# A change to a kernel

A Trainium2 kernel in raw Bass. Each change is traced through the code before it is run; then its result is given, and at the end why.

## The kernel

This version passes the check below. Parts that the changes do not touch are left out, as marked.

~~~python
from collections import namedtuple
from contextlib import ExitStack
import concourse.bass as bass
from concourse import mybir
F32 = mybir.dt.float32
F32R = mybir.dt.float32r
BF16 = mybir.dt.bfloat16
I32 = mybir.dt.int32
U32 = mybir.dt.uint32
ALU = mybir.AluOpType
ACT = mybir.ActivationFunctionType
AX = mybir.AxisListType
P = 128
HEADS = 16
EPS = 1e-5
def due(n):
    return not isinstance(n, int) or n > 0
def at(step, i, count, first=0):
    if first <= i < count:
        step(i)
def build(nc, x, ctx_in, wqT, bq, wkT, bk, wvT, bv, woT, bo, gateT, ebias, w1, w2, w3, out):
    B, S, D = x.shape
    K = ctx_in.shape[1]
    DH = D // HEADS
    E, _, HID = w1.shape
    T = B * S
    SCALE = float(DH) ** -0.5
    QUADS, PAIRS, HALVES = B // 4, B // 2, 2 * B
    HC = (HID + P - 1) // P
    CHUNK = [min(P, HID - c * P) for c in range(HC)]
    EARLY = QUADS * 3 // 4
    PART = EARLY, QUADS - EARLY
    T_OF = [4 * S * n for n in PART]
# ... lines 34 to 39 stand in the diff
    VW = 32
    B_Q = HEADS
    assert S == P and D == P and HEADS == 16 and DH == 8 and B % 4 == 0
    xs_dram = [nc.dram_tensor(f"expert_rows{i}", [E * n + SPARE, ROW], F32, kind="Internal").ap()
               for i, n in enumerate(CAP)]
    qk_dram = nc.dram_tensor("head_rows", [2, P, 4 * P + 4 * K], F32, kind="Internal").ap()
# ... lines 46 to 51 stand in the diff
        def ps(name, shape, dt=F32):
            return stack.enter_context(nc.psum_tensor(name, shape, dt))
        names = iter(range(10 ** 6))
        def sem(name):
            return stack.enter_context(nc.semaphore(name))
        wq_s, wk_s, wv_s, wo_s = (sb(n, [P, D]) for n in ("wq_s", "wk_s", "wv_s", "wo_s"))
        gate_s = sb("gate_s", [P, E])
        bq_s, bk_s, bqs_s = sb("bq_s", [P, 1]), sb("bk_s", [P, 1]), sb("bqs_s", [P, 1])
        bv_s, bo_b, bo_sum, eb_b = sb("bv_s", [P, 1]), sb("bo_b", [P, D]), sb("bo_sum", [P, D]), sb("eb_b", [P, E])
# ... lines 61 to 64 left out
        ident = sb("ident", [P, P])
        before = sb("before", [P, P], BF16)
# ... lines 67 to 81 left out
        qs, ks = sb("qs", [P, 3, 4, 2, 2, P], F32R), sb("ks", [P, 3, 4, 2 * K], F32R)
        v1 = sb("v1", [P, 8 * HEADS * VW])
# ... lines 84 to 86 left out
        rden, on, onT = sb("rden", [P, 16, 2]), sb("on", [P, 2, D]), sb("onT", [P, 2 * P])
        xn2, xn2T = sb("xn2", [P, 2, 4, D]), sb("xn2T", [P, 4 * P])
        lmax, ex, esum, rsum = sb("lmax", [P, 4]), sb("ex", [P, 4, E]), sb("esum", [P, 4]), sb("rsum", [P, 4])
        prb, biased = sb("prb", [P, 4, E]), sb("biased", [P, 4, E])
        top, topi = sb("top", [P, 4, 8]), sb("topi", [P, 4, 8], U32)
        chosen = sb("chosen", [P, 2, 5, 2, E], BF16)
        gate_w, gates = sb("gate_w", [P, 4, 2, E]), sb("gates", [P, 2, 4, 2])
        row_of = sb("row_of", [P, 2, 5, E])
# ... lines 95 to 112 stand in the diff
        free += 2 * HID
        hidT = v1[:, free:free + 2 * HC * P].rearrange("p (h c t) -> p h c t", h=2, c=HC)
# ... lines 115 to 122 stand in the diff
        hT_b, y_b = m_a, u_b
        def xT_b(t):
            return score_b[:, 1, t * P:t * P + P] if t < 2 else turned_b[:, 1, 0:P] if t == 2 else m_c[:, 0:P]
        weights, ffn_weights, consts = sem("weights"), sem("ffn_weights"), sem("consts")
        late_weights, cleared_q, cleared_v = sem("late_weights"), sem("cleared_q"), sem("cleared_v")
        ready, bo_p, bo_ready = (sem(n) for n in ("ready", "bo_p", "bo_ready"))
        spare_r, linked = sem("spare_r"), sem("linked")
        weights_h, weights_l = sem("weights_h"), sem("weights_l")
        piece_in = [sem(f"piece_in{n}") for n in range(2)]
        ATTENTION = ("stats1 var1 eps1 mean1 rstd1 shift1 xn xbo T T_e qk qh ql kh kl v v_e S max mT nm_e ST exp PV "
                     "U back rden on onT onT_e O x2 stats2 var2 eps2 mean2 rstd2 shift2 xn2 xn2T xn2T_e logits "
                     "lmax lsub ex esum rsum prb biased top topi chosen gate_w gates pos row_of place_w places "
                     "rows placed").split()
        c = namedtuple("Attention", ATTENTION)(*[sem("a_" + n) for n in ATTENTION])
        x_in, c_in = [sem(f"x_in{n}") for n in range(3)], [sem(f"c_in{n}") for n in range(3)]
        qk_out, nm_out, nm_in = sem("qk_out"), sem("nm_out"), sem("nm_in")
# ... lines 139 to 148 stand in the diff
        block = stack.enter_context(nc.Block())
        N_WEIGHTS, N_LATE, N_CONSTS, N_READY = 7, 5, 18, 3
        PIECES = 2 * E
        STACK_Q, STACK_K = 16 * 6, 16 * 3
# ... lines 153 to 156 left out
        def tile(step, t):
            if 0 <= t < NT:
                step(t, t % 4)
# ... lines 160 to 164 left out
        def settled(eng):
            eng.nop(nofuse=True)
        @block.sync
        def _(eng):
# ... lines 169 to 184 left out
            def stack_q(p):
                eng.wait_ge(qk_out, 16 * (p + 1))
                if due(4 * p - 8): eng.wait_ge(c.ST, 4 * p - 8)
# ... lines 188 to 193 left out
            def stack_k(p):
                eng.wait_ge(qk_out, 16 * (p + 1))
                eng.wait_ge(consts, N_CONSTS)
                if due(4 * p - 8): eng.wait_ge(c.ST, 4 * p - 8)
# ... lines 198 to 205 left out
            def stack_maxima(p):
                eng.wait_ge(nm_out, 16 * (p + 1))
                if due(4 * p - 8): eng.wait_ge(c.ST, 4 * p - 8)
# ... lines 209 to 216 left out
            for dst, src in ((wq_s, wqT), (wk_s, wkT), (wv_s, wvT)):
                eng.dma_start(dst[:, :], src).then_inc(weights, 16)
# ... lines 219 to 225 left out
            for dst, src in ((bo_b, bo), (eb_b, ebias)):
                n = src.shape[0]
                eng.dma_start(dst[:, :], src.rearrange("(a n) -> a n", a=1).broadcast_to((P, n))).then_inc(late_weights, 16)
            def later(n):
# ... lines 230 to 234 left out
                if 5 <= n < 5 + E - 1:
                    if n == 5:
                        eng.wait_ge(pad_rows, 2)
                    for i in range(2):
                        r = E * CAP[i] + (n - 5) * P
                        eng.dma_start(xs_dram[i][r:r + P, :], padding[:, :]).then_inc(spare_r, 16)
            for n in range(-6, QUADS + 6):
# ... lines 242 to 255 left out
                at(load_piece, n + 3, QUADS)
                later(n)
            end_rows = [eng.alloc_register(f"end_row{e}") for e in range(E)]
            def pad_ends(i):
                eng.wait_ge(ended, i + 1)
                eng.load(end_rows, ends[0:1, i, :])
# ... lines 262 to 281 stand in the diff
            def y_load(n):
                q, i = n % YB, n >= EARLY
                if n < YB: eng.wait_ge(c.ST, HALVES)
                if due(n - YB + 1): eng.wait_ge(total, n - YB + 1)
                first = (n - EARLY * i) * LG
# ... lines 287 to 303 stand in the diff
        @block.gpsimd
        def _(eng):
            made = [0]
            def const(ins):
                ins.then_inc(consts, 1)
                made[0] += 1
                eng.wait_ge(consts, made[0])
            const(eng.memset(minus_half[:, :], -0.5))
            const(eng.memset(ident[:, :], 0.0))
            const(eng.affine_select(out=ident[:, :], in_=ident[:, :], compare_op=ALU.not_equal, fill=1.0,
                                    base=0, pattern=[[-1, P]], channel_multiplier=1))
            const(eng.memset(before[:, :], 1.0))
            const(eng.affine_select(out=before[:, :], in_=before[:, :], compare_op=ALU.is_gt, fill=0.0,
                                    base=0, pattern=[[1, P]], channel_multiplier=-1))
            const(eng.memset(ones[:, :], 1.0))
            const(eng.iota(iota_e[:, :], [[1, E]], base=0, channel_multiplier=0,
                           allow_small_or_imprecise_dtypes=True))
            for i in range(2):
                const(eng.iota(region_less[:, i, :], [[CAP[i], E]], base=1 - P, channel_multiplier=0,
                               allow_small_or_imprecise_dtypes=True))
            const(eng.memset(upto_e[:, :, :], 1.0))
            const(eng.affine_select(out=upto_e[:, :, :], in_=upto_e[:, :, :], compare_op=ALU.is_ge, fill=0.0,
                                    base=0, pattern=[[1, E], [-1, E]], channel_multiplier=0))
            for i, dst in enumerate((row_of[:, 1, 4, :], second_row[:, :])):
# ... lines 328 to 334 stand in the diff
            assert made[0] == N_CONSTS
            eng.memset(padding[:, 0:D], 0.0).then_inc(pad_rows, 1)
            eng.memset(padding[:, D:ROW].bitcast(I32), NOWHERE).then_inc(pad_rows, 1)
            def clear_values(p):
                part = v1[:, p * 2 * HEADS * VW:(p + 1) * 2 * HEADS * VW]
                eng.memset(part, 0.0).then_inc(cleared_v, 1)
                eng.wait_ge(cleared_v, 2 * p + 1)
                settled(eng)
                eng.memset(part.rearrange("p (n w) -> p n w", w=VW)[:, :, DH:DH + 1], 1.0).then_inc(cleared_v, 1)
            def rstd(m, var, used, eps, mean, rstd_, shift, mv, ve, mn, rs, sh):
                def run(n):
# ... lines 346 to 349 left out
                    eng.tensor_scalar(ve[:, h, :], mv[:, h, :, 1], EPS, None, ALU.add).then_inc(eps, 1)
                    eng.tensor_scalar(mn[:, h, :], mv[:, h, :, 0], -1.0, None, ALU.mult).then_inc(mean, 1)
# ... lines 352 to 357 left out
                    eng.tensor_tensor(sh[:, h, :], mn[:, h, :], rs[:, h, :], ALU.mult).then_inc(shift, 1)
                return run
            def keep_input(p):
# ... lines 361 to 364 left out
                eng.tensor_tensor(x2[:, 2 * p:2 * p + 2, :], x_s[:, p % 3, :].rearrange("p (b d) -> p b d", b=2),
                                  bo_sum[:, :].unsqueeze(1).broadcast_to((P, 2, D)), ALU.add).then_inc(c.xbo, 1)
            def gated_rows(b):
# ... lines 368 to 372 left out
                eng.tensor_tensor(rows[:, h, :, 0:D], xn2[:, n % 2, u:u + 1, :].broadcast_to((P, 2, D)),
                                  gates[:, n % 2, u, :].unsqueeze(2).broadcast_to((P, 2, D)), ALU.mult).then_inc(c.rows, 1)
# ... lines 375 to 391 left out
            rstd2 = rstd(4, c.var2, c.xn2, c.eps2, c.mean2, c.rstd2, c.shift2, mv2, ve2, mn2, rs2, sh2)
            for n in range(-6, QUADS - 2):
# ... lines 394 to 397 left out
                at(scatter, 4 * n - 4, B)
                at(scatter, 4 * n - 3, B)
                at(scatter, 4 * n - 2, B)
                at(scatter, 4 * n - 1, B)
# ... lines 402 to 419 stand in the diff
                if part == 0:
                    gated_rows(b)
                else:
# ... lines 423 to 434 stand in the diff
                eng.memset(qs[:, p, :, :, :, :].bitcast(F32), 0.0).then_inc(cleared_q, 1)
            clear_queries(0)
            eng.wait_ge(weights, 16 * N_WEIGHTS)
            for dst, src in ((wq_p, wq_s), (wk_p, wk_s)):
                eng.tensor_scalar(dst[:, :].rearrange("p (h d e) -> p h e d", e=2, d=DH),
                                  src[:, :].rearrange("p (h e d) -> p h e d", e=2, d=DH),
                                  SCALE if src is wq_s else 1.0, None, ALU.mult).then_inc(ready, 1)
            eng.tensor_scalar(bqs_s[:, :], bq_s[:, :], SCALE, None, ALU.mult).then_inc(ready, 1)
            eng.wait_ge(bo_p, 1)
            eng.tensor_tensor(bo_sum[:, :], bo_b[:, :], m_c[:, 0:D], ALU.add).then_inc(bo_ready, 1)
            def stats1(b):
# ... lines 446 to 449 left out
                eng.bn_stats(st1[:, b % 4, :], x_s[:, p % 3, u * D:u * D + D]).then_inc(c.stats1, 1)
# ... lines 451 to 456 left out
            def low_q(p):
# ... lines 458 to 460 left out
                eng.scalar_tensor_tensor(out=qk[:, p % 2, QL], in0=m_a[:, 0:2 * P], scalar=bqs_s[:, 0:1],
                                         in1=qk[:, p % 2, QH], op0=ALU.add, op1=ALU.subtract).then_inc(c.ql, 1)
            def low_k(p):
# ... lines 464 to 466 left out
                eng.scalar_tensor_tensor(out=qk[:, p % 2, KL], in0=m_a[:, 2 * P:2 * P + 2 * K], scalar=bk_s[:, 0:1],
                                         in1=qk[:, p % 2, KH], op0=ALU.add, op1=ALU.subtract).then_inc(c.kl, 1)
# ... lines 469 to 480 left out
            def divide(m):
                eng.wait_ge(c.rden, m + 1)
                if due(m): eng.wait_ge(c.onT, m)
                eng.tensor_tensor(on[:, :, :].rearrange("p b (t j d) -> p (b t) j d", j=2, d=DH),
                                  o_all[:, :, 0:2 * DH + 2].rearrange("p t (j e) -> p t j e", j=2)[:, :, :, 0:DH],
                                  rden[:, :, :].unsqueeze(3).broadcast_to((P, 16, 2, DH)), ALU.mult).then_inc(c.on, 1)
            def residual(m):
                eng.wait_ge(c.O, m + 1)
                eng.wait_ge(c.xbo, m + 1)
                two = x2[:, 2 * m:2 * m + 2, :].rearrange("p b d -> p (b d)")
                eng.tensor_tensor(two, m_c[:, 0:2 * D], two, ALU.add).then_inc(c.x2, 1)
            def stats2(b):
                eng.wait_ge(c.x2, b // 2 + 1)
                if due(b - 3): eng.wait_ge(c.var2, b - 3)
                settled(eng)
                eng.bn_stats(st2[:, b % 4, :], x2[:, b, :]).then_inc(c.stats2, 1)
            def var2(b):
                n, u = b // 4, b % 4
                eng.wait_ge(c.stats2, b + 1)
                if due(n - 1): eng.wait_ge(c.shift2, n - 1)
                settled(eng)
                eng.bn_aggr(mv2[:, n % 2, u, :], st2[:, u, :]).then_inc(c.var2, 1)
# ... lines 503 to 505 left out
            def logit_max(n):
                eng.wait_ge(c.logits, n + 1)
                if due(n): eng.wait_ge(c.lsub, n)
                eng.tensor_reduce(lmax[:, :], logit, AX.X, ALU.max).then_inc(c.lmax, 1)
            def logit_shift(n):
                eng.wait_ge(c.lmax, n + 1)
                if due(n): eng.wait_ge(c.prb, n)
                eng.tensor_tensor(ex[:, :, :], logit, over_e(lmax[:, :]), ALU.subtract).then_inc(c.lsub, 1)
            def ex_sum(n):
                eng.wait_ge(c.ex, n + 1)
                if due(n): eng.wait_ge(c.rsum, n)
                eng.tensor_reduce(esum[:, :], ex[:, :, :], AX.X, ALU.add).then_inc(c.esum, 1)
            def share(n):
                eng.wait_ge(c.esum, n + 1)
                if due(n): eng.wait_ge(c.prb, n)
                eng.reciprocal(rsum[:, :], esum[:, :]).then_inc(c.rsum, 1)
            def probabilities(n):
                eng.wait_ge(c.rsum, n + 1)
                if due(n): eng.wait_ge(c.gate_w, n)
                eng.tensor_tensor(prb[:, :, :], ex[:, :, :], over_e(rsum[:, :]), ALU.mult).then_inc(c.prb, 1)
            def bias(n):
                eng.wait_ge(c.prb, n + 1)
                if due(n): eng.wait_ge(c.topi, 4 * n)
                eng.tensor_tensor(biased[:, :, :], prb[:, :, :], eb_b[:, :].unsqueeze(1).broadcast_to((P, 4, E)),
                                  ALU.add).then_inc(c.biased, 1)
            def best(b):
                eng.wait_ge(c.biased, b // 4 + 1)
                if due(b - 3): eng.wait_ge(c.topi, b - 3)
                settled(eng)
                eng.max(top[:, b % 4, :], biased[:, b % 4, :]).then_inc(c.top, 1)
            def best_index(b):
                eng.wait_ge(c.top, b + 1)
                if due(b // 4): eng.wait_ge(c.chosen, b // 4)
                settled(eng)
                eng.max_index(topi[:, b % 4, :], top[:, b % 4, :], biased[:, b % 4, :]).then_inc(c.topi, 1)
            def one_hot(n):
                eng.wait_ge(c.topi, 4 * n + 4)
                if due(n - 1): eng.wait_ge(c.pos, n - 1)
                if due(n - 1): eng.wait_ge(c.place_w, n - 1)
                eng.tensor_tensor(
                    chosen[:, n % 2, 0:4, :, :],
                    iota_e[:, :].unsqueeze(1).unsqueeze(1).broadcast_to((P, 4, 2, E)),
                    topi[:, :, 0:2].unsqueeze(3).broadcast_to((P, 4, 2, E)), ALU.is_equal).then_inc(c.chosen, 1)
            def gate_parts(n):
                eng.wait_ge(c.chosen, n + 1)
                if due(n): eng.wait_ge(c.gates, n)
                eng.tensor_tensor(gate_w[:, :, :, :], chosen[:, n % 2, 0:4, :, :],
                                  prb[:, :, :].unsqueeze(2).broadcast_to((P, 4, 2, E)), ALU.mult).then_inc(c.gate_w, 1)
            def gate_sums(n):
                eng.wait_ge(c.gate_w, n + 1)
                if due(4 * n - 4): eng.wait_ge(c.rows, 4 * n - 4)
                eng.tensor_reduce(gates[:, n % 2, :, :], gate_w[:, :, :, :], AX.X, ALU.add).then_inc(c.gates, 1)
            def rank(n):
                h = n % 2
                eng.wait_ge(c.pos, n + 1)
                if due(n): eng.wait_ge(c.row_of, n)
                if due(n - 1): eng.wait_ge(c.place_w, n - 1)
                eng.tensor_tensor(
                    row_of[:, h, :, :], m_b[:, 4 * E:9 * E].rearrange("p (b e) -> p b e", e=E),
                    (second_row[:, :] if n == EARLY else row_of[:, 1 - h, 4, :]).unsqueeze(1).broadcast_to((P, 5, E)),
                    ALU.add).then_inc(c.row_of, 1)
            def place_parts(n):
                h = n % 2
                eng.wait_ge(c.row_of, n + 1)
                if due(n): eng.wait_ge(c.places, n)
                eng.tensor_tensor(place_w[:, :, :, :], chosen[:, h, 0:4, :, :],
                                  row_of[:, h, 0:4, :].unsqueeze(2).broadcast_to((P, 4, 2, E)),
                                  ALU.mult).then_inc(c.place_w, 1)
            def place_sums(n):
                eng.wait_ge(c.place_w, n + 1)
                for h in range(2):
                    if due(n - 1): eng.wait_ge(scat[h], 64 * (n - 1))
                with nc.allow_low_precision(reason="row numbers are whole and below 2**24"):
                    eng.tensor_reduce(places[:, n % 2, :, :], place_w[:, :, :, :], AX.X, ALU.add).then_inc(c.places, 1)
# ... lines 580 to 584 left out
            def link(ins):
                ins.then_inc(linked, 1)
                made[0] += 1
                eng.wait_ge(linked, made[0])
            def sums(out, parts):
                link(eng.tensor_reduce(out, parts, AX.X, ALU.add))
# ... lines 591 to 618 stand in the diff
                at(logit_max, n - 2, QUADS)
                at(var2, 4 * n - 3, B)
                at(logit_shift, n - 2, QUADS)
                at(low_q, 2 * n + 4, PAIRS)
                at(maxima, 8 * n + 10, HALVES)
                at(ex_sum, n - 2, QUADS)
                at(low_k, 2 * n + 4, PAIRS)
                at(clear_queries, 2 * n + 5, 3)
                at(share, n - 2, QUADS)
                at(residual, 2 * n - 1, PAIRS)
# ... lines 629 to 663 left out
                at(place_sums, n - 2, QUADS)
# ... lines 665 to 669 left out
                at(residual, 2 * n, PAIRS)
                at(low_part, n + 1, QUADS)
                at(stats2, 4 * n, B)
                at(stats2, 4 * n + 1, B)
                at(maxima, 8 * n + 17, HALVES)
# ... lines 675 to 681 stand in the diff
                if due(t - 1): eng.wait_ge(f.hT, t - 1)
                eng.tensor_tensor(hid[:, h, :], h3_b[h][:, 0:HID], act[:, h, :], ALU.mult).then_inc(f.hid, 1)
            def hidden(t, q):
                h = q % 2
                eng.wait_ge(f.hT, t + 1)
                if due(t - 1): eng.wait_ge(f.y, t - 1)
                eng.tensor_copy(hidT[:, h, :, :],
                                hT_b[:, 0:HC * P].rearrange("p (c t) -> p c t", c=HC)).then_inc(f.hT_e, 1)
            def tokens_low(t, q):
                eng.wait_ge(f.xT_h, max(t + 1, 2))
                if t == 0: eng.wait_ge(qk_out, 16 * PAIRS)
                if due(t - 3): eng.wait_ge(f.h, t - 3)
                eng.tensor_tensor(xsT_l[:, q, :], xT_b(t), xsT_h[:, q, :], ALU.subtract).then_inc(f.xT_l, 1)
            def add_up(n):
                q, whole = n % YB, x2[:, n * LG:n * LG + LG, :]
                eng.wait_ge(y_in[q], (n - q) * 4 + 16)
# ... lines 698 to 742 stand in the diff
            var2(4 * n - 3)
            logit_shift(k)
            ex_sum(k)
            share(k)
            residual(2 * n - 1)
            probabilities(k)
            stats2(4 * n - 2)
            bias(k)
            denominators(2 * n)
            best(4 * k)
            stats2(4 * n - 1)
# ... lines 754 to 758 left out
            var2(4 * n - 1)
            best(4 * k + 3)
            best_index(4 * k + 1)
            best_index(4 * k + 2)
            best_index(4 * k + 3)
            one_hot(k)
            gate_parts(k)
            tile(tokens_low, 0)
            tile(tokens_low, 1)
            place(k)
            denominators(2 * n + 1)
# ... lines 770 to 785 stand in the diff
        def _(eng):
            eng.wait_ge(ready, N_READY)
            def normalise1(b):
# ... lines 789 to 791 left out
                eng.activation(xn[:, b % 4, :], x_s[:, p % 3, u * D:u * D + D], ACT.Identity,
                               bias=sh1[:, p % 2, u:u + 1], scale=rs1[:, p % 2, u:u + 1]).then_inc(c.xn, 1)
# ... lines 794 to 797 left out
            def high_q(p):
                eng.wait_ge(c.qk, p + 1)
                if due(p - 1): eng.wait_ge(qk_out, 16 * (p - 1))
                eng.activation(qk[:, p % 2, QH], m_a[:, 0:2 * P], ACT.Identity, bias=bqs_s[:, 0:1]).then_inc(c.qh, 1)
            def high_k(p):
                eng.wait_ge(c.qk, p + 1)
                if due(p - 1): eng.wait_ge(qk_out, 16 * (p - 1))
                eng.activation(qk[:, p % 2, KH], m_a[:, 2 * P:2 * P + 2 * K], ACT.Identity,
                               bias=bk_s[:, 0:1]).then_inc(c.kh, 1)
            def values(p):
                part = 2 * HEADS * VW
                eng.wait_ge(c.v, p + 1)
                eng.wait_ge(cleared_v, min(2 * p + 2, 8))
                if due(4 * p - 12): eng.wait_ge(c.PV, 4 * p - 12)
                eng.activation(
                    v1[0:K, p % 4 * part:p % 4 * part + part].rearrange("k (n w) -> k n w", w=VW)[:, :, 0:DH],
                    m_a[0:K, 0:2 * D].rearrange("k (n d) -> k n d", d=DH), ACT.Copy).then_inc(c.v_e, 1)
# ... lines 815 to 818 left out
            def exps(g):
                eng.wait_ge(c.ST, g + 1)
                if due(g - 1): eng.wait_ge(c.PV, g - 1)
                eng.activation(pT[0:K, g % 2 * 1024:g % 2 * 1024 + 1024].rearrange("k (a t) -> k a t", a=2),
                               turned_b[0:K, :, :], ACT.Exp).then_inc(c.exp, 1)
            def context(m):
                eng.wait_ge(c.PV, 4 * m + 4)
# ... lines 826 to 838 left out
            def normed(n):
                eng.wait_ge(c.xn2T, n + 1)
                if due(n): eng.wait_ge(c.logits, n)
                eng.activation(xn2T[:, :], m_b[:, :], ACT.Copy).then_inc(c.xn2T_e, 1)
            def router(n):
                eng.wait_ge(c.lsub, n + 1)
                eng.activation(ex[:, :, :], ex[:, :, :], ACT.Exp).then_inc(c.ex, 1)
# ... lines 846 to 883 left out
            def tokens_high(t, q):
                eng.wait_ge(f.xT, max(t + 1, 2))
                if t == 0: eng.wait_ge(qk_out, 16 * PAIRS)
                if due(t - 3): eng.wait_ge(f.h, t - 3)
                eng.activation(xsT_h[:, q, :], xT_b(t), ACT.Copy).then_inc(f.xT_h, 1)
            def silu(t, q):
                h = q % 2
                eng.wait_ge(f.h, t + 1)
                if due(t - 1): eng.wait_ge(f.hid, t - 1)
                eng.activation(act[:, h, :], h1_b[h][:, 0:HID], ACT.Silu).then_inc(f.act, 1)
            def result(t, q):
                eng.wait_ge(f.y, t + 1)
                if due(t - q): eng.wait_ge(tile_out[q], (t - q) * 4)
                eng.activation(y_s[:, q, :], y_b[:, 0:D], ACT.Copy).then_inc(f.y_e, 1)
            def store(n):
                eng.wait_ge(total, n + 1)
                dst = out.rearrange("b s d -> s b d")[:, n * LG:n * LG + LG, :]
                eng.dma_start(dst, x2[:, n * LG:n * LG + LG, :]).then_inc(stored[n % YB], 16)
# ... lines 902 to 908 left out
            for r in range(NT + 2):
# ... lines 910 to 915 left out
                    normalise2(4 * n + 1)
                if r == 2:
                    normalise2(4 * n + 2)
# ... lines 919 to 934 stand in the diff
                eng.wait_ge(stored[q], 16 * (QUADS // YB))
        @block.tensor
        def _(eng):
            eng.wait_ge(consts, N_CONSTS)
            eng.wait_ge(late_weights, 16 * N_LATE)
            eng.matmul(m_c[:, 0:D], bv_s[:, 0:1].broadcast_to((P, P)), wo_s[:, :],
                       start=True, stop=True).then_inc(bo_p, 1)
            eng.wait_ge(bo_ready, 1)
            def keep_clock_up(n, into=m_c):
                for _ in range(n):
                    eng.matmul(into[:, :], ones[:, :], ones[:, 0:1].broadcast_to((P, 512)), start=True, stop=True)
# ... lines 946 to 984 left out
            def turn_maxima(p):
# ... lines 986 to 989 left out
                eng.transpose(m_c[0:2 * HEADS, 0:P], nm[:, p % 2, :], ident[:, :]).then_inc(c.mT, 1)
            def turned_scores(g):
# ... lines 992 to 1002 left out
                ins.then_inc(c.ST, 1)
            def mix(g):
# ... lines 1005 to 1017 left out
                ins.then_inc(c.PV, 1)
            def turn_back(m):
# ... lines 1020 to 1023 left out
                else:
                    if due((m - 3) // 2): eng.wait_ge(c.row_of, (m - 3) // 2)
# ... lines 1026 to 1028 left out
            def turn_normed(n):
                eng.wait_ge(c.xn2, 4 * n + 4)
                eng.wait_ge(c.on, min(2 * n + 4, PAIRS))
                if due(n): eng.wait_ge(c.row_of, n)
# ... lines 1033 to 1041 left out
            def ranks(n):
                eng.wait_ge(c.chosen, n + 1)
                eng.wait_ge(c.on, min(2 * n + 5, PAIRS))
                picked = chosen[:, n % 2, :, :, :]
                for k in range(2):
                    eng.matmul(m_b[:, 4 * E:9 * E], before[:, :], picked[:, :, k, :], start=(k == 0), stop=False)
                for b in range(4):
                    for k in range(2):
                        ins = eng.matmul(m_b[:, (5 + b) * E:9 * E], ones[:, :],
                                         picked[:, b:b + 1, k, :].broadcast_to((P, 4 - b, E)),
                                         start=False, stop=(b == 3 and k == 1))
                ins.then_inc(c.pos, 1)
# ... lines 1054 to 1067 left out
            for n in range(-6, QUADS):
# ... lines 1069 to 1102 left out
                at(turned_scores, 8 * n + 7, HALVES)
                at(turn_inputs, 2 * n + 5, PAIRS)
                at(mix, 8 * n + 6, HALVES)
                at(scores, 8 * n + 13, HALVES)
# ... lines 1107 to 1113 stand in the diff
            def expert(t, group):
# ... lines 1115 to 1129 stand in the diff
                if due(t - 1): eng.wait_ge(f.hid, t - 1)
                e = expert(t, t - q)
                tok = xsT_h[:, q, :], xsT_l[:, q, :]
                cols = bass.ds(e * HID, HID)
                three_passes(eng, h1_b[h][:, 0:HID], tok, (w1_h[:, cols], w1_l[:, cols]))
                three_passes(eng, h3_b[h][:, 0:HID], tok, (w3_h[:, cols], w3_l[:, cols])).then_inc(f.h, 1)
            def turn_hidden(t, q):
                h = q % 2
                eng.wait_ge(f.hid, t + 1)
                if due(t): eng.wait_ge(f.hT_e, t)
                for k in range(HC):
                    ins = eng.transpose(hT_b[0:CHUNK[k], k * P:k * P + P],
                                        hid[:, h, k * P:k * P + CHUNK[k]], ident[:, :])
                ins.then_inc(f.hT, 1)
            def down(t, q):
                h = q % 2
                eng.wait_ge(f.hT_e, t + 1)
                if due(t): eng.wait_ge(f.y_e, t)
                e = expert(t, t - t % 4 if q == 0 else t - t % 4 + 4)
                for k in range(HC):
                    ins = eng.matmul(y_b[:, 0:D], hidT[0:CHUNK[k], h, k, :],
                                     w2_s[0:CHUNK[k], k, bass.ds(e * D, D)],
# ... lines 1152 to 1161 stand in the diff
            turn_back(PAIRS - 1)
            out_proj(PAIRS - 2)
            experts(0)
            for r in range(NT + 2):
# ... lines 1166 to 1176 stand in the diff
    import concourse.bacc as bacc
    from concourse.bass_utils import run_bass_kernel_spmd
    p = "L0_xattn_"
    laid = {
# ... lines 1181 to 1196 left out
~~~

## The check

Each version is built for the chip and then run in the instruction-level simulator with its race detector on. The run must end, and the outputs must be finite and agree with the reference within bounds. A version can fail by a data race, a semaphore race, a deadlock, NaN or inf, wrong values, a read of memory that it has not written, or a refusal by the build. The simulator fills memory that was never written with NaN and refuses most reads of bytes that still belong to an earlier tile.

## Change 1, to the kernel above

~~~diff
--- before.py
+++ after.py
@@ -34,6 +34,7 @@
     CAP = [n + P for n in T_OF]
     NT_OF = [2 * n // P + E - 1 for n in T_OF]
     NT, NT0 = sum(NT_OF), NT_OF[0]
+    assert NT0 <= P
     SPARE = (E - 1) * P
     ROW = D + 1
     NOWHERE = 4 * T
@@ -46,6 +47,7 @@
     nm_dram = nc.dram_tensor("maxima", [2, 2 * B_Q * P], F32, kind="Internal").ap()
     y_dram = [nc.dram_tensor(f"expert_results{i}", [2 * n, D], F32, kind="Internal").ap()
               for i, n in enumerate(T_OF)]
+    table_dram = nc.dram_tensor("tile_table", [2, 2, P], I32, kind="Internal").ap()
     with ExitStack() as stack:
         def sb(name, shape, dt=F32):
             return stack.enter_context(nc.sbuf_tensor(name, shape, dt))
@@ -95,18 +97,20 @@
         place_w, places = sb("place_w", [P, 4, 2, E]), sb("places", [P, 2, 4, 2], I32)
         rows = sb("rows", [P, 2, 2, ROW])
         second_row = sb("second_row", [P, E])
-        region_less = sb("region_less", [1, 2, E])
-        upto_e = sb("upto_e", [1, E, E])
-        cnt, ntile, jump = sb("cnt", [1, E], I32), sb("ntile", [1, E], I32), sb("jump", [1, E])
-        part, upto = sb("part", [1, E, E]), sb("upto", [1, E])
-        tvec, passed, skip = sb("tvec", [1, NT0]), sb("passed", [1, NT0]), sb("skip", [1, NT0])
-        passes, skips = sb("passes", [1, NT0, E]), sb("skips", [1, NT0, E])
+        region_less = sb("region_less", [P, 2, E])
+        upto_e = sb("upto_e", [P, E, E])
+        cnt, ntile, jump = sb("cnt", [P, E], I32), sb("ntile", [P, E], I32), sb("jump", [P, E])
+        part, upto = sb("part", [P, E, E]), sb("upto", [P, E])
+        tvec, passed, skip = sb("tvec", [P, 1]), sb("passed", [P, 1]), sb("skip", [P, 1])
+        passes, skips = sb("passes", [P, E]), sb("skips", [P, E])
+        tile_col = sb("tile_col", [P, 2, 2], I32)
         ends = sb("ends", [1, 2, E], I32)
         t_exp, t_row = sb("t_exp", [1, 8 + (NT + 3) // 4 * 4], I32), sb("t_row", [1, NT], I32)
-        where = sb("where", [P, 4], I32)
-        xs = v1[:, 0:4 * ROW].rearrange("p (q r) -> p q r", q=4)
+        NX = 12
+        old_q = qs[:, :, :, :, :, :].rearrange("p r s e b q -> p r (s e b q)").bitcast(F32)
+        xs = old_q[:, 2, 0:NX * ROW].rearrange("p (q r) -> p q r", q=NX)
         xsT_h, xsT_l = (qk[:, n, 0:4 * P].rearrange("p (q t) -> p q t", q=4) for n in range(2))
-        free = 4 * ROW
+        free = 0
         act = v1[:, free:free + 2 * HID].rearrange("p (h n) -> p h n", h=2)
         free += 2 * HID
         hid = v1[:, free:free + 2 * HID].rearrange("p (h n) -> p h n", h=2)
@@ -115,8 +119,7 @@
         free += 2 * HC * P
         y_s = v1[:, free:free + 4 * D].rearrange("p (q d) -> p q d", q=4)
         LG, YB = 4, 4
-        old_q = qs[:, :, :, :, :, :].rearrange("p r s e b q -> p (r s e b q)").bitcast(F32)
-        both = old_q[:, 0:YB * LG * 2 * D].rearrange("p (y g k d) -> p y g k d", y=YB, g=LG, k=2)
+        both = old_q[:, 0:2, :].rearrange("p r n -> p (r n)").rearrange("p (y g k d) -> p y g k d", y=YB, g=LG, k=2)
         score_b, turned_b = ps("score_b", [P, 2, 512]), ps("turned_b", [P, 2, 512])
         u_b, m_a, m_b, m_c = (ps(n, [P, 512]) for n in ("u_b", "m_a", "m_b", "m_c"))
         h1_b, h3_b = (score_b[:, 0, :], score_b[:, 1, :]), (turned_b[:, 0, :], turned_b[:, 1, :])
@@ -139,10 +142,10 @@
         stacked_q, stacked_k = sem("stacked_q"), sem("stacked_k")
         scat = [sem(f"scat{n}") for n in range(2)]
         table, ended, padded, pad_rows = sem("table"), sem("ended"), sem("padded"), sem("pad_rows")
-        blank = sem("blank")
-        EXPERTS = "xT xT_h xT_l where h act hid hT hT_e y y_e".split()
+        counted, table_out = sem("counted"), sem("table_out")
+        EXPERTS = "xT xT_h xT_l h act hid hT hT_e y y_e".split()
         f = namedtuple("Experts", EXPERTS)(*[sem("f_" + n) for n in EXPERTS])
-        tile_in = [sem(f"tile_in{n}") for n in range(4)]
+        tile_in = [sem(f"tile_in{n}") for n in range(NX)]
         tile_out = [sem(f"tile_out{n}") for n in range(4)]
         y_in = [sem(f"y_in{n}") for n in range(YB)]
         added, total, stored = sem("added"), sem("total"), [sem(f"stored{n}") for n in range(YB)]
@@ -262,20 +265,30 @@
                 for reg in end_rows:
                     row = bass.RuntimeValue.of_register_unchecked(reg).with_bounds(min_val=0, max_val=E * CAP[i] - P)
                     eng.dma_start(xs_dram[i][bass.ds(row, P), :], padding[:, :]).then_inc(padded, 16)
+            def write_table(i):
+                n, first = NT_OF[i], NT0 * i
+                eng.wait_ge(counted, 2 * (i + 1))
+                eng.wait_ge(linked, 1)
+                for k in range(2):
+                    eng.dma_start(table_dram[i, k].rearrange("(p a) -> p a", a=1), tile_col[:, i, k:k + 1]
+                                  ).then_inc(table_out, 16)
+                eng.wait_ge(table_out, 32 * (i + 1))
+                for k, dst in enumerate((t_row[0:1, first:first + n], t_exp[0:1, 4 + first:4 + first + n])):
+                    eng.dma_start(dst, table_dram[i, k:k + 1, 0:n]).then_inc(table, 16)
             def tiles_ready(i):
                 for h in range(2):
                     eng.wait_ge(scat[h], 16 * 4 * sum(PART[:i + 1]))
                 eng.wait_ge(padded, 16 * E * (i + 1))
                 eng.wait_ge(spare_r, 16 * 2 * (E - 1))
-                eng.wait_ge(table, 2 * (i + 1))
+                eng.wait_ge(table, 32 * (i + 1))
             def tile_load(t, q):
                 i = t >= NT0
-                if t == 0:
-                    eng.wait_ge(c.PV, HALVES - 12)
-                if due(t - 3): eng.wait_ge(f.xT, t - 3)
-                if due(t - 3): eng.wait_ge(f.where, t - 3)
+                if t == 0: eng.wait_ge(c.ST, HALVES - 8)
+                if due(t - NX + 1):
+                    eng.wait_ge(f.xT, t - NX + 1)
+                    eng.wait_ge(tile_out[q], ((t - NX) // 4 + 1) * 16)
                 row = eng.value_load(t_row[0:1, t:t + 1], min_val=0, max_val=E * CAP[i] + SPARE - P)
-                eng.dma_start(xs[:, q, :], xs_dram[i][bass.ds(row, P), :]).then_inc(tile_in[q], 16)
+                eng.dma_start(xs[:, t % NX, :], xs_dram[i][bass.ds(row, P), :]).then_inc(tile_in[t % NX], 16)
             def results_there(i):
                 for q in range(4):
                     eng.wait_ge(tile_out[q], 16 * ((sum(NT_OF[:i + 1]) - q + 3) // 4))
@@ -287,17 +300,21 @@
                 src = y_dram[i].rearrange("(p b k) d -> p b k d", p=P, k=2)[:, first:first + LG, :, :]
                 eng.dma_start(both[:, q, :, :, :], src).then_inc(y_in[q], 16)
             pad_ends(0)
+            write_table(0)
             tiles_ready(0)
             for t in range(NT):
-                if t == NT0 - 12:
+                if t == NT0 - 30:
+                    write_table(1)
+                if t == NT0 - 20:
                     pad_ends(1)
                 if t == NT0:
                     tiles_ready(1)
                 tile(tile_load, t)
-                if t == NT0 + 5:
+                n = t - NT0 - 10
+                if n == 0:
                     results_there(0)
-                if t >= NT0 + 5 and (t - NT0 - 5) % 2 == 0:
-                    at(y_load, (t - NT0 - 5) // 2, EARLY)
+                if n >= 0 and n % 2 == 0:
+                    at(y_load, n // 2, EARLY)
             results_there(1)
             for n in range(EARLY, QUADS):
                 y_load(n)
@@ -328,7 +345,7 @@
                 const(eng.iota(dst, [[CAP[i], E]], base=0, channel_multiplier=0, allow_small_or_imprecise_dtypes=True))
             for i, dst in enumerate((place_of[:, 0:4 * EARLY, :], place_of[:, 4 * EARLY:B, :])):
                 const(eng.iota(dst, [[2, 4 * PART[i]], [1, 2]], base=0, channel_multiplier=2 * 4 * PART[i]))
-            const(eng.iota(tvec[:, :], [[1, NT0]], base=0, channel_multiplier=0,
+            const(eng.iota(tvec[:, :], [[1, 1]], base=0, channel_multiplier=1,
                            allow_small_or_imprecise_dtypes=True))
             const(eng.memset(chosen[:, :, :, :, :], 0.0))
             const(eng.memset(ks[:, :, :, :].bitcast(F32), 1.0))
@@ -402,18 +419,14 @@
                 at(rstd2, n + 1, QUADS)
                 at(rstd1, 2 * n + 11, PAIRS)
                 at(clear_values, 2 * n + 11, 4)
-            def keep_places(t, q):
-                eng.wait_ge(tile_in[q], (t - q) * 4 + 16)
-                if due(t - q): eng.wait_ge(tile_out[q], (t - q) * 4)
-                settled(eng)
-                eng.tensor_copy(where[:, q:q + 1], xs[:, q, D:ROW].bitcast(I32)).then_inc(f.where, 1)
             def results(t, q):
                 i = t >= NT0
                 eng.wait_ge(f.y_e, t + 1)
-                eng.wait_ge(f.where, t + 1)
+                if t < NX: eng.wait_ge(tile_in[t], 16)
                 settled(eng)
+                where = xs[:, t % NX, D:ROW].bitcast(I32)
                 eng.indirect_dma_start(
-                    y_dram[i], bass.IndirectOffsetOnAxis(ap=where[:, q:q + 1], axis=0), y_s[:, q, :], None,
+                    y_dram[i], bass.IndirectOffsetOnAxis(ap=where, axis=0), y_s[:, q, :], None,
                     bounds_check=2 * T_OF[i] - 1, oob_is_err=False).then_inc(tile_out[q], 16)
             def part_of_sending(n):
                 b, part = divmod(n, 3)
@@ -423,12 +436,11 @@
                     send(b, part - 1)
             for r in range(-2, NT + 2):
                 tile(results, r - 2)
-                if r == 3:
+                if r == 5:
                     rstd2(QUADS - 1)
-                for n, first in ((QUADS - 3, -2), (QUADS - 2, 14), (QUADS - 1, 27)):
-                    if first <= r < first + 12:
-                        part_of_sending(12 * n + r - first)
-                tile(keep_places, r + 1)
+                for n, first in ((QUADS - 3, -2), (QUADS - 2, 22), (QUADS - 1, 46)):
+                    if r in range(first, first + 24, 2):
+                        part_of_sending(12 * n + (r - first) // 2)
         @block.vector
         def _(eng):
             def clear_queries(p):
@@ -591,28 +603,22 @@
             def tile_counts(i):
                 last = sum(PART[:i + 1])
                 eng.wait_ge(c.row_of, last)
-                final = row_of[0:1, (last - 1) % 2, 4, :]
-                eng.tensor_copy(ends[:, i, :], final).then_inc(ended, 1)
+                final = row_of[:, (last - 1) % 2, 4, :]
+                eng.tensor_copy(ends[:, i, :], final[0:1, :]).then_inc(ended, 1)
                 link(eng.tensor_tensor(cnt[:, :], final, region_less[:, i, :], ALU.subtract))
                 link(eng.tensor_scalar(ntile[:, :], cnt[:, :], P.bit_length() - 1, None, ALU.logical_shift_right))
                 link(eng.tensor_scalar(jump[:, :], ntile[:, :], -float(P), float(CAP[i]), ALU.mult, ALU.add))
                 link(eng.tensor_tensor(part[:, :, :], upto_e[:, :, :],
-                                       ntile[:, :].unsqueeze(1).broadcast_to((1, E, E)), ALU.mult))
+                                       ntile[:, :].unsqueeze(1).broadcast_to((P, E, E)), ALU.mult))
                 sums(upto[:, :], part[:, :, :])
             def tile_rows(i):
-                n, first = NT_OF[i], NT0 * i
-                link(eng.tensor_tensor(passes[:, 0:n, :], tvec[:, 0:n].unsqueeze(2).broadcast_to((1, n, E)),
-                                       upto[:, :].unsqueeze(1).broadcast_to((1, n, E)), ALU.is_ge))
-                link(eng.tensor_tensor(skips[:, 0:n, :], passes[:, 0:n, :],
-                                       jump[:, :].unsqueeze(1).broadcast_to((1, n, E)), ALU.mult))
-                sums(skip[:, 0:n], skips[:, 0:n, :])
-                eng.scalar_tensor_tensor(out=t_row[:, first:first + n], in0=tvec[:, 0:n], scalar=float(P),
-                                         in1=skip[:, 0:n], op0=ALU.mult, op1=ALU.add).then_inc(table, 1)
-            def tile_experts(i):
-                n, first = NT_OF[i], 4 + NT0 * i
-                sums(passed[:, 0:n], passes[:, 0:n, :])
-                eng.tensor_scalar(t_exp[:, first:first + n], passed[:, 0:n], float(E - 1), None, ALU.min
-                                  ).then_inc(table, 1)
+                link(eng.tensor_tensor(passes[:, :], tvec[:, :].broadcast_to((P, E)), upto[:, :], ALU.is_ge))
+                link(eng.tensor_tensor(skips[:, :], passes[:, :], jump[:, :], ALU.mult))
+                sums(skip[:, :], skips[:, :])
+                sums(passed[:, :], passes[:, :])
+                eng.scalar_tensor_tensor(out=tile_col[:, i, 0:1], in0=tvec[:, :], scalar=float(P),
+                                         in1=skip[:, :], op0=ALU.mult, op1=ALU.add).then_inc(counted, 1)
+                eng.tensor_scalar(tile_col[:, i, 1:2], passed[:, :], float(E - 1), None, ALU.min).then_inc(counted, 1)
             link(eng.memset(t_exp[:, :], 0))
             for n in range(-6, QUADS - 1):
                 at(var2, 4 * n - 4, B)
@@ -675,7 +681,6 @@
                 if n == EARLY + 1:
                     tile_counts(0)
             tile_rows(0)
-            tile_experts(0)
             def gated(t, q):
                 h = q % 2
                 eng.wait_ge(f.act, t + 1)
@@ -698,45 +703,50 @@
                 eng.tensor_tensor(whole, whole, both[:, q, :, 0, :], ALU.add).then_inc(added, 1)
                 eng.wait_ge(added, n + 1)
                 eng.tensor_tensor(whole, whole, both[:, q, :, 1, :], ALU.add).then_inc(total, 1)
-            def pick(n):
-                for u in range(4):
-                    best(4 * n + u)
-            def index(n):
-                for u in range(4):
-                    best_index(4 * n + u)
-                one_hot(n)
-                gate_parts(n)
-            def gate(n):
-                ex_sum(n)
-                share(n)
-                probabilities(n)
-                bias(n)
             def place(n):
                 rank(n)
                 place_parts(n)
                 gate_sums(n)
                 place_sums(n)
             def last_quads(r):
-                n, m = QUADS - 2, QUADS - 1
                 if r == 2:
+                    stats2(B - 4)
+                    stats2(B - 3)
+                if r == 3:
                     stats2(B - 2)
                     stats2(B - 1)
-                    var2(B - 4)
-                    var2(B - 3)
-                if r == 3:
-                    var2(B - 2)
-                    var2(B - 1)
-                for k, first in ((n, 6), (m, 18)):
+                if r == 4:
+                    for b in range(B - 4, B):
+                        var2(b)
+                for n, first in ((QUADS - 2, 6), (QUADS - 1, 26)):
                     if r == first:
-                        logit_max(k)
-                        logit_shift(k)
-                    if r == first + 2: gate(k)
-                    if r == first + 3: pick(k)
-                    if r == first + 4: index(k)
-                    if r == first + 6: place(k)
-                if r == 30: tile_counts(1)
-                if r == 31: tile_rows(1)
-                if r == 32: tile_experts(1)
+                        logit_max(n)
+                        logit_shift(n)
+                    if r == first + 2:
+                        ex_sum(n)
+                        share(n)
+                    if r == first + 3:
+                        probabilities(n)
+                        bias(n)
+                    if r in (first + 4, first + 5):
+                        b = 4 * n + 2 * (r - first - 4)
+                        best(b)
+                        best(b + 1)
+                    if r in (first + 6, first + 7):
+                        b = 4 * n + 2 * (r - first - 6)
+                        best_index(b)
+                        best_index(b + 1)
+                    if r == first + 8:
+                        one_hot(n)
+                        gate_parts(n)
+                    if r == first + 10:
+                        rank(n)
+                        place_parts(n)
+                    if r == first + 11:
+                        gate_sums(n)
+                        place_sums(n)
+                if r == 39: tile_counts(1)
+                if r == 41: tile_rows(1)
             n, k = QUADS - 1, QUADS - 3
             var2(4 * n - 4)
             logit_max(k)
@@ -770,16 +780,13 @@
             divide(2 * n + 1)
             residual(2 * n)
             for r in range(NT + 2):
+                if r == 1: residual(PAIRS - 1)
+                tile(gated, r)
+                tile(tokens_low, r + 2)
                 tile(hidden, r - 1)
-                if r == 1:
-                    residual(PAIRS - 1)
-                    stats2(B - 4)
-                    stats2(B - 3)
-                tile(tokens_low, r + 2)
-                tile(gated, r)
                 last_quads(r)
-                if r >= NT0 + 7 and (r - NT0 - 7) % 2 == 0:
-                    at(add_up, (r - NT0 - 7) // 2, EARLY)
+                if r >= NT0 + 9 and (r - NT0 - 9) % 2 == 0:
+                    at(add_up, (r - NT0 - 9) // 2, EARLY)
             for n in range(EARLY, QUADS):
                 add_up(n)
         @block.scalar
@@ -919,16 +926,16 @@
                     normalise2(4 * n + 3)
                 if r == 4: normed(n)
                 if r == 7: router(n)
-                if r == 9:
+                if r == 20:
                     normalise2(4 * m)
                     normalise2(4 * m + 1)
-                if r == 10:
+                if r == 21:
                     normalise2(4 * m + 2)
                     normalise2(4 * m + 3)
-                if r == 16: normed(m)
-                if r == 19: router(m)
-                if r >= NT0 + 8 and (r - NT0 - 8) % 2 == 0:
-                    at(store, (r - NT0 - 8) // 2, EARLY)
+                if r == 24: normed(m)
+                if r == 27: router(m)
+                if r >= NT0 + 10 and (r - NT0 - 10) % 2 == 0:
+                    at(store, (r - NT0 - 10) // 2, EARLY)
             for n in range(EARLY, QUADS):
                 store(n)
             for q in range(YB):
@@ -1107,7 +1114,7 @@
                 at(turn_heads, 2 * n, PAIRS)
                 at(mix, 8 * n + 7, HALVES)
                 at(project, 2 * n + 5, PAIRS)
-            eng.wait_ge(table, 2)
+            eng.wait_ge(table, 32)
             eng.wait_ge(ffn_weights, 16 * HC)
             eng.wait_ge(weights_l, PIECES)
             near = [eng.alloc_register(f"expert{n}") for n in range(8)]
@@ -1115,15 +1122,15 @@
                 return eng.snap(near[t - group + 4], min_val=0, max_val=E - 1)
             def experts(group):
                 if group < NT0 <= group + 4:
-                    eng.wait_ge(table, 4)
+                    eng.wait_ge(table, 64)
                 eng.load(near, t_exp[0:1, group:group + 8])
             def tokens(t, q):
-                eng.wait_ge(tile_in[q], (t - q) * 4 + 16)
+                eng.wait_ge(tile_in[t % NX], 16 * (t // NX + 1))
                 if t == 0: eng.wait_ge(c.max, HALVES)
                 if t == 2: eng.wait_ge(c.exp, HALVES)
                 if t == 3: eng.wait_ge(c.x2, PAIRS)
                 if t >= 4: eng.wait_ge(f.xT_l, t)
-                eng.transpose(xT_b(t), xs[:, q, 0:D], ident[:, :]).then_inc(f.xT, 1)
+                eng.transpose(xT_b(t), xs[:, t % NX, 0:D], ident[:, :]).then_inc(f.xT, 1)
             def up(t, q):
                 h = q % 2
                 eng.wait_ge(f.xT_l, 3 if t == 1 else t + 1)
@@ -1152,10 +1159,10 @@
                                      start=(k == 0), stop=(k == HC - 1))
                 ins.then_inc(f.y, 1)
             def last_quads(r):
-                for n, first in ((QUADS - 2, 3), (QUADS - 1, 15)):
+                for n, first in ((QUADS - 2, 3), (QUADS - 1, 23)):
                     if r == first: turn_normed(n)
                     if r == first + 2: logits(n)
-                    if r == first + 8: ranks(n)
+                    if r == first + 12: ranks(n)
             tile(tokens, 0)
             tile(tokens, 1)
             ranks(QUADS - 3)
@@ -1166,11 +1173,11 @@
                 tile(up, r)
                 if r % 4 == 3 and r + 1 < NT + 2:
                     experts(r + 1)
-                tile(turn_hidden, r - 1)
                 if r == 0: turn_heads(PAIRS - 1)
                 if r == 1: out_proj(PAIRS - 1)
                 tile(tokens, r + 2)
                 tile(down, r - 2)
+                tile(turn_hidden, r - 1)
                 last_quads(r)
 def kernel(**inputs):
     import numpy as np
~~~

### Trace

1. Hunks in order.
- Setup: `assert NT0 <= P`, and a new DRAM `table_dram`.
- Buffers: the table scratch goes from 1 to P partitions; `tile_col` is new; `where` goes. `xs` moves from `v1` to ring slot 2 of `qs` with `NX = 12` slots, and `act`, `hid`, `hidT`, `y_s` move down to `v1` offset 0.
- Views and semaphores: `both` is rewritten over slots 0 and 1. `counted` and `table_out` arrive, `blank` and `f.where` go, and `tile_in` becomes 12 semaphores.
- Sync: `write_table`, new guards in `tile_load`, later `y_load`.
- Pool: `tvec` iota, no `keep_places`, `where` read from `xs`, sends spread over rounds.
- Vector: per-partition table arithmetic, reordered loop, later quads.
- Scalar: later rounds. PE: table waits 32 and 64, `tile_in[t % NX]`, `turn_hidden` last.

2. Sizes. One `qs` slot is 4·2·2·128 = 2048 words. `xs` needs 12·129 = 1548, so it fits. `both` needs 4·4·2·128 = 4096, exactly slots 0 and 1. A narrow SBUF tensor already reserves its bytes on all partitions, so widening to P costs nothing, and dropping the NT0·E tables saves space. About nine semaphores net arrive on a count near 130, against the 256 on the core, of which some are reserved.

3. B is not printed. `spare_r` needs E-1 pads per part from n = 5 below QUADS+6, and PIECES = 2E is loaded by `at(load_piece, n + 3, QUADS)`, which suggests 2E = QUADS. B = 64, E = 8 gives QUADS 16, EARLY 12, PAIRS 32, NT0 = 96+7 = 103, NT = 103+39 = 142. The new assert holds (103 ≤ 128). A smaller B such as 32 would put `NT0 - 30` near 21 and break the schedule, so the forecast depends on this reading; the numbers 46+24 and NT0-30 fit it.

4. Is slot 2 free when `xs` is first loaded? `if t == 0: eng.wait_ge(c.ST, HALVES - 8)` means 120 halves, pairs 0 to 29 done. `stack_q` waits `c.ST, 4 * p - 8`, the release of pair p-3 in a ring of three. Pairs 30 and 31 use slots 0 and 1; pair 29 uses slot 2. 120 = 4·30 covers pair 29 exactly. `y_load` on slots 0 and 1 waits for all HALVES. Closed.

5. Slot reuse. `tile_load(12)` waits `f.xT` ≥ 1 and `tile_out[0]` ≥ 16, which is tile 0's scatter. For t = 50, q = 2, t-12 = 38, wait (38//4+1)·16 = 160: tile 38 is the tenth with q = 2. The last, t = 141: tile 129, q = 1, 33·16 = 528, right. Could tile t+4's increments fill the count early? `results(t+4)` needs `f.y_e`, and `result` first waits `tile_out[q], (t - q) * 4`, so one scatter per q is in flight. `tokens` waits 16·(t//12+1), and the next load to that slot follows the scatter, so that count cannot be met early.

6. Offsets read straight from `xs`. For t < 12 Pool waits `tile_in[t]`. For t ≥ 12 no wait is printed; is the DMA ordered? PE waits `tile_in` before transposing tile t; `f.xT`, `f.xT_h`, ..., `f.y`, `f.y_e` follow, and `down(t)` is later on PE than that wait. Pool waits `f.y_e, t + 1`. The chain orders the write before the read, and step 5 protects the bytes until the scatter is complete. The operand is a [P,1] 4-byte view in SBUF, legal.

7. `v1` at offset 0. `act` and the start of `hid` overlay pair 28's part, the rest of `hid`, `hidT` and `y_s` the next ones. First writer is `silu(0)` after `f.h`, which comes from `up(0)`, issued after every `mix`; the skill's PE page states that matmuls complete in program order. So no PV read remains. Closed.

8. Table values. Is `final` equal on all partitions? `row_of[..., 4, :]` gets `before` times the always-zero group 4 of `chosen`, then `ones` products, plus the previous group 4, whose seed iota has channel multiplier 0. Equal on all. `region_less` and `upto_e` also have multiplier 0. `tvec` is p, so partition p computes tile p's row as p·128 plus the jumps passed, the old formula. The values of partitions at n and above are stored but not loaded back. Intermediate results pass through `link`.

9. Table path. The two final ops each raise `counted`; sync waits 2(i+1), stores both [128,1] int32 columns, waits `table_out` 32(i+1), the full count, then loads. Dtypes match, so no cast. `linked` ≥ 1 orders the `t_exp` memset first. Part 1 writes `t_exp` from 107. PE's group 96 reads 96..103 and needs no wait; group 100 reads 100..107 and `100 < 103 <= 104` waits 64. The highest group, 140, reads to 147, within 152. Increments beyond 32 start only after sync has itself waited 32. `t_row` parts are disjoint. Closed.

10. Deadlock, sync. `write_table(1)` at t = 73 waits for Vector round 41. Loads to 72 are out, and round 41 needs tile 43. `pad_ends(1)` at 83 needs round 39. `tiles_ready(1)` at 103 needs Pool round 68, which needs tiles near 70. Fine.

11. Deadlock, engines, round 1. PE: `up(1)` (needs `xT_l` 3, `tokens_low(2)` of round 0), `out_proj(31)`, `tokens(3)` waiting `c.x2` 32, then `turn_hidden(0)`. Vector: `residual(31)` first, then `gated(1)`, `tokens_low(3)`, `hidden(0)`. Vector's old order, with `hidden(0)` ahead of `residual`, would have locked against PE's new order; the new one does not. Steady round: `down(r-2)` needs `hidden(r-2)` of round r-1; `turn_hidden(r-1)` needs `gated(r-1)`; both precede. Scalar's round order is partly left out, but nothing printed makes it need a later Vector round.

12. Late quads. stats2(60..63) at 2 and 3 need `var2` ≥ 57..60, already 60. `var2` at 4; Pool `rstd2(15)` at 5. Pool part-0 sends of quad 13 fall at -2, 4, 10, 16, so `rows` 56 precedes normalise2 at 20. PE turn 23, Scalar normed 24, logits 25, Vector shift 26, router 27, sums 28. one_hot 34, ranks 35, rank 36, `gate_sums(15)` at 37 needing `rows` 56, then `place_sums(15)` needing `scat` 64·14, sent by Pool 20. tile_counts 39. Quad 14 goes alike: 3, 4, 5, 6, 7, 8, 14, 15, 16, 17. `bias(15)` needs `topi` 60, done at 13. No cycle.

13. Tail. Sync at 113 runs `results_there(0)` for tiles up to 102, all loaded. `add_up(k)` at Vector 112+2k follows `tokens_low(114+2k)`, whose load comes after `y_load(k)`, and that waits only `c.ST` ≥ HALVES (k < 4) or `total` ≥ k-3 (from k = 4). `store(k)` at 113+2k needs `add_up(k)`. The last early round, 113+22 = 135, is below 142. Closed.

14. Weighing. No certain fault appears. The riskiest access is the 12-slot `xs` in slot 2 of `qs`; it is closed by `c.ST, HALVES - 8` and the `tile_out` wait in `tile_load`. The residual risk is the unprinted B and the left-out Scalar round. The forecast is that the run ends with right values.

Verdict before the run: it passes the check (chance of passing: 79 in 100).

### Result

The version passed the check. It also gave the right result on a Trainium2 chip.

## Why change 1 passed

A near version failed with a data race:

~~~text
RaceCondition: Single-core race (core 0)
READ(qs) without proper synchronization with prior op WRITE(qs) that updates tile_in0 to 32, but this READ only waited on tile_in0 >= 16. The prior op is SDMA packets on HWDGE queue of SP (qSPDynamicHW) engines 0,1,2,3,4,5,6,7,8,9,10,11,12,13,14,15 (#517 on engine 0).
Prior Instruction I-1318 :  SP DMACopy out=[dt.float32@qs_set+4096:[[6144, 128], [1, 129]], R64[SP_bcreg0_lo:SP_bcreg0_hi]] in=[dt.float32@expert_rows0_set:R[SP_tmp_1316][[129, 128], [1, 129]], R64[SP_bcreg0_lo:SP_bcreg0_hi]] queue=qSPDynamicHW mode=Copy oob_is_err=True cce_op=AluOpType.bypass single_packet=False ant_dge_precooked=True  update:S[tile_in0]+=16
[cut]
~~~

From that version to this one:

~~~diff
--- before.py
+++ after.py
@@ -1131,5 +1131,5 @@
                 if t == 3: eng.wait_ge(c.x2, PAIRS)
                 if t >= 4: eng.wait_ge(f.xT_l, t)
-                eng.transpose(xT_b(t), xs[:, q, 0:D], ident[:, :]).then_inc(f.xT, 1)
+                eng.transpose(xT_b(t), xs[:, t % NX, 0:D], ident[:, :]).then_inc(f.xT, 1)
             def up(t, q):
                 h = q % 2
~~~

The riskiest part is the widening of the expert token ring from four slots to `NX = 12`, because every use of `xs` must then be indexed modulo 12 and agree with the semaphore beside it. `tile_load` writes `xs[:, t % NX, :]` and raises `tile_in[t % NX]`; `tokens` waits `tile_in[t % NX]` for `16 * (t // NX + 1)` and transposes `xs[:, t % NX, 0:D]`. Wait and read name the same slot.

The near version kept `xs[:, q, 0:D]` in that transpose, with q = t % 4. The message reports a read of `qs` that had waited only for `tile_in0 >= 16`, while the write, the SP DMA I-1318 at `qs_set+4096`, takes `tile_in0` to 32. Offset 4096 is two slots of 2048 words, so it is slot 0 of `xs`; 32 is its second load, tile 12. The message does not print the reader, but the transpose is the only line that differs, so the reader is a transpose of a tile with q = 0 reading slot 0 under another slot's wait. It is tile 8: `tokens(12)` itself waits for 32, and `tokens(4)` stands ahead of `down(0)`, behind whose result tile 12's load waits through `tile_out`.

Reuse is held by the `f.xT` and `tile_out` waits in `tile_load`. The rule, that a read must be synchronized with the prior write it touches, here by a wait for that write's increment, comes from the message; that only the full count of 16 means landed data comes from the Trainium skill's DMA page.

The trace in hindsight. Steps 5 and 6 decided it: the `tile_in` wait paired with slot t % 12, and `tile_out` guarding reuse. Step 1 quoted the wait's index but no step quoted the transpose's own `t % NX`, the line the near version lacked.

One count is off: step 2's nine net semaphores are eight, 8 more in `tile_in` and 2 new, less `blank` and `f.where`. The recounts hold: 12·129 = 1548 of 2048, `c.ST` 120 for pair 29, `tile_out` 160 for t = 50 and 528 for t = 141.

Step 3 guessed B = 64 and E = 8. The message's pitch 6144 and offset 4096 confirm the ring layout, not B. Steps 11 and 12 leaned on left-out Scalar lines; the pass settles that this build ends without deadlock.

To carry over. When a ring of buffers is resized, check that the load's destination, its semaphore, the consumer's wait and the consumer's read all use the new modulus.
